# A change to a kernel

A Trainium2 kernel in raw Bass. Each change is traced through the code before it is run; then its result is given, and at the end why.

## The inputs

From the reference program:

~~~python
kernel_name = 'mk_hybrid_d1_jaxref_r8_5d40c2'
~~~

The reference program's inputs, by name, type and shape:

~~~text
L0_attn_a_x: float32 [16, 512, 128]
L0_attn_a_wq: float32 [128, 128]
L0_attn_a_wk: float32 [128, 128]
L0_attn_a_wv: float32 [128, 128]
L0_attn_a_wo: float32 [128, 128]
L0_attn_a_gn_w: float32 [128]
L0_attn_a_gn_b: float32 [128]
L0_attn_b_omega: float32 [128]
L0_attn_b_log_gamma: float32 [128]
L0_attn_b_dt: float32 []
L0_attn_b_W_psi: float32 [256, 128]
L0_attn_b_b_psi: float32 [256]
L0_attn_b_W_phi: float32 [256, 128]
L0_attn_b_b_phi: float32 [256]
L0_attn_b_W_gate: float32 [128, 128]
L0_attn_b_b_gate: float32 [128]
L0_ffn_ln1_w: float32 [128]
L0_ffn_ln1_b: float32 [128]
L0_ffn_ln2_w: float32 [128]
L0_ffn_ln2_b: float32 [128]
L0_ffn_w_qkv: float32 [128, 384]
L0_ffn_b_qkv: float32 [384]
L0_ffn_w_o: float32 [128, 128]
L0_ffn_b_o: float32 [128]
L0_ffn_w_gate: float32 [128, 8]
L0_ffn_w1: float32 [8, 128, 512]
L0_ffn_b1: float32 [8, 512]
L0_ffn_w2: float32 [8, 512, 128]
L0_ffn_b2: float32 [8, 128]
~~~

## The kernel

This version passes the check below. Parts that the changes do not touch are left out, as marked.

~~~python
from contextlib import ExitStack
import numpy as np
import concourse.bass as bass
from concourse import mybir
F32 = mybir.dt.float32
F32R = mybir.dt.float32r
I32 = mybir.dt.int32
U32 = mybir.dt.uint32
ALU = mybir.AluOpType
ACT = mybir.ActivationFunctionType
AX_X = mybir.AxisListType.X
B, T, C = 16, 512, 128
P = 128
TT = T // P
NH = 16
DH = C // NH
G = 4
NG = NH // G
# ... lines 19 to 21 left out
NE, NHID = 8, 512
HC = NHID // P
# ... lines 24 to 35 left out
def shape_constants():
    lo, hi = np.log(np.float32(1.0 - 0.999)), np.log(np.float32(1.0 - 0.9))
    gammas = (1.0 - np.exp(np.linspace(float(lo), float(hi), NH).astype(np.float32))).astype(np.float32)
# ... lines 39 to 55 left out
    return {
# ... lines 57 to 63 left out
        "c_experts": np.tile(np.arange(NE, dtype=np.float32), (P, TT)),
# ... lines 65 to 68 left out
        self.sem, self.per = sem, per
    def at(self, run, k):
        return run * self.per + k
def build(nc, a, out):
    with ExitStack() as ctx:
# ... lines 74 to 82 left out
        experts = sb("experts", [P, TT, NE])
# ... lines 84 to 93 left out
        w_gate = sb("w_gate", [P, NE])
        w1_hi = sb("w1_hi", [P, NE, NHID], F32R)
        w1_lo = sb("w1_lo", [P, NE, NHID], F32R)
        b1 = sb("b1", [P, NE * HC])
        w2 = sb("w2", [P, NE * HC, P])
        b2 = sb("b2", [NE, P])
# ... lines 100 to 112 left out
        with nc.sbuf_tensor("qk_hi", [P, 2, T], F32R) as qk_hi, nc.sbuf_tensor("qk_lo", [P, 2, T], F32R) as qk_lo:
# ... lines 114 to 116 left out
        val = sb("val", [P, TT * NH * (DH + 1) + HR])
        val_heads = val[:, 0:TT * NH * (DH + 1)].rearrange("p (t h r) -> p t h r", t=TT, h=NH)
        Qs = sb("Qs", [P, NG, T], F32R)
        Km = sb("Km", [P, NH, T], F32R)
# ... lines 121 to 123 left out
        qk_f = head_out[:, 0:2, :]
# ... lines 125 to 127 left out
        stat = sb("stat", [P, 8, 6])
        mv = sb("mv", [P, 8, 2])
        small = sb("small", [P, 8, 8])
        gn = sb("gn", [P, 6, NG])
        zn = probs[:, 0, 0, :].rearrange("p (t c) -> p t c", t=TT)
        hid = sb("hid", [P, 2, HC, T])
        tn = hid[:, 1, 2, :].rearrange("p (t c) -> p t c", t=TT)
        tT = hid[:, 1, 3, :]
# ... lines 136 to 138 left out
        t_hi = sb("t_hi", [P, T], F32R)
        t_lo = sb("t_lo", [P, T], F32R)
        logits = sb("logits", [P, TT, NE])
# ... lines 142 to 145 left out
        hot = sb("hot", [P, 2, TT, NE])
        we = sb("we", [P, TT, NE])
        weT = sb("weT", [NE, T])
# ... lines 149 to 155 left out
        sig = qk_f[:, 0, :]
        phi = probs[:, 0, 0:2, :].rearrange("p a t -> p (a t)").rearrange("p (t e) -> p t e", t=TT)
        Hn = probs[:, 1, 0:2, :].rearrange("p a (t c) -> p a t c", t=TT)
        bank = [ctx.enter_context(nc.psum_tensor(f"bank{i}", [P, T], F32)) for i in range(8)]
# ... lines 160 to 164 left out
        O_BANK, H_BANK = 5, 6
# ... lines 166 to 173 left out
        def signal(name, per):
            s = sem(name)
            sems.append(s)
            signals[name] = Signal(s, per)
            return signals[name]
        x_in = [sem("x_in"), sem("x1_in")]
        sems.extend(x_in)
        stored_it = sem("stored_it")
        sems.append(stored_it)
        vec_step = sem("vec_step")
        sems.append(vec_step)
        normed = signal("normed", 1)
        normT = signal("normT", 1)
# ... lines 187 to 193 stand in the diff
        k_kept = signal("k_kept", NG)
        k_kept_v = signal("k_kept_v", 0)
        r_scores = signal("r_scores", 3 * NH)
        r_diag = signal("r_diag", NH)
        r_rest = signal("r_rest", 2 * NH)
        r_summed = signal("r_summed", NG)
        r_kept = signal("r_kept", NG)
        gn_local = signal("gn_local", 2)
        gn_mean = signal("gn_mean", 2)
        gn_done = signal("gn_done", NG)
        r_out = signal("r_out", 1)
        a_scores = signal("a_scores", NH * TT)
        a_max = signal("a_max", NH * TT)
        a_qm = signal("a_qm", NG)
        a_qm_kept = signal("a_qm_kept", NG)
        a_scoresT = signal("a_scoresT", NH * TT)
        a_exp = signal("a_exp", NH * TT)
        a_pv = signal("a_pv", NG * TT)
        a_kept = signal("a_kept", NG)
        a_outT = signal("a_outT", NG)
        a_ctx = signal("a_ctx", NG)
# ... lines 215 to 226 stand in the diff
        m_gap_exp = signal("m_gap_exp", 1)
        m_we = signal("m_we", 1)
        m_weT = signal("m_weT", 1)
        m_weT_kept = signal("m_weT_kept", 1)
        m_bias = signal("m_bias", 1)
        m_hid = signal("m_hid", NE * HC)
        m_gelu = signal("m_gelu", NE * HC)
        m_out = signal("m_out", NE)
        m_acc = signal("m_acc", NE + 1)
        s_normed = signal("s_normed", 1)
        s_normT = signal("s_normT", 1)
        s_aT = signal("s_aT", 1)
        s_proj = signal("s_proj", 3)
# ... lines 240 to 244 left out
        with nc.Block() as block:
            loads = []
            @block.sync
            def _(sp):
                def load(dst, src):
                    loads.append(1)
                    sp.dma_start(dst, src).then_inc(loaded, 16)
                load(ident[:], a["c_identity"])
                load(hid[:, 0, :, :].rearrange("p c t -> p (c t)"), a["c_spread"])
                load(probs[:, :, :, :].rearrange("p a g t -> p (a g) t")[:, 0:NE, :],
                     a["L0_ffn_w1"].rearrange("e d h -> d e h"))
                load(qk_decay[:, 0, :], a["c_q_decay"])
                load(qk_decay[:, 1, :], a["c_k_decay"])
                load(causal[:], a["c_causal"])
                load(average[:], a["c_average"])
                load(ones_row[:], a["c_ones_row"])
                load(experts[:].rearrange("p t e -> p (t e)"), a["c_experts"])
                load(h[:, 0].rearrange("p t c -> p (t c)"), a["c_time"])
                for i, n in enumerate(("wq", "wk", "wv")):
                    load(w_ret[:, i, :], a["L0_attn_a_" + n])
                load(w_qkv[:].rearrange("p a n -> p (a n)"), a["L0_ffn_w_qkv"])
                for i in range(2):
                    load(b_qk[:, i:i + 1], a["L0_ffn_b_qkv"][C * i:C * (i + 1)].rearrange("(p o) -> p o", o=1))
                load(b_v[:], a["L0_ffn_b_qkv"][2 * C:3 * C].partition_broadcast(P))
                load(b_o[:], a["L0_ffn_b_o"].partition_broadcast(P))
                load(b_phi[:], a["L0_attn_b_b_phi"].partition_broadcast(P))
                load(w_o[:], a["L0_ffn_w_o"])
                for i, n in enumerate(("ln1_w", "ln1_b", "ln2_w", "ln2_b")):
                    load(ln_wb[:, i:i + 1], a["L0_ffn_" + n].rearrange("(p o) -> p o", o=1))
                load(w_gate[:], a["L0_ffn_w_gate"])
                load(b1[:], a["L0_ffn_b1"])
                load(w2[:], a["L0_ffn_w2"].rearrange("e (c p) n -> p (e c) n", p=P))
                load(b2[:], a["L0_ffn_b2"])
                load(w_psi[:], a["L0_attn_b_W_psi"])
                load(w_sgate[:], a["L0_attn_b_W_gate"])
                load(w_phi[:], a["L0_attn_b_W_phi"])
                load(b_psi[:], a["L0_attn_b_b_psi"])
                load(small[:, 0, 0:1], a["L0_attn_b_b_gate"].rearrange("(p o) -> p o", o=1))
                load(small[:, 1, 0:1], a["L0_attn_b_omega"].rearrange("(p o) -> p o", o=1))
                load(small[:, 2, 0:1], a["L0_attn_b_log_gamma"].rearrange("(p o) -> p o", o=1))
                load(small[:, 3, 0:1], a["L0_attn_b_dt"].partition_broadcast(P))
                sp.wait_ge(setup_step, 1)
                for g in range(G):
                    rows = slice(HR * g, HR * g + DH)
                    load(wo_ret[rows, :, :],
                         a["L0_attn_a_wo"].rearrange("(t g d) n -> g d t n", g=G, d=DH)[g])
                    load(gn_w[rows, :], a["L0_attn_a_gn_w"][g])
                    load(gn_b[rows, :], a["L0_attn_a_gn_b"][g])
                sp.wait_ge(loaded, 16 * len(loads))
            n_loads = len(loads)
            @block.vector
            def _(dve):
                done = [0]
                def link(ins):
                    done[0] += 1
                    ins.then_inc(setup_step, 1)
                    dve.wait_ge(setup_step, done[0])
# ... lines 302 to 312 left out
                w1_f = probs[:, :, :, :].rearrange("p a g t -> p (a g) t")[:, 0:NE, :]
                link(dve.tensor_copy(w1_hi[:], w1_f))
                link(dve.tensor_tensor(w1_lo[:], w1_f, w1_hi[:].bitcast(F32), ALU.subtract))
                dve.tensor_scalar(nb_sgate[:], small[:, 0, 0:1], -1.0, None, ALU.mult)
                link(dve.tensor_scalar(small[:, 4, 0:1], small[:, 3, 0:1], -1.0, None, ALU.mult))
                link(dve.tensor_tensor(small[:, 4, 0:1], small[:, 4, 0:1], small[:, 3, 0:1], ALU.max))
                ang, turns, red = h[:, 0].rearrange("p t c -> p (t c)"), aT[:], tT
                link(dve.tensor_scalar(ang, ang, small[:, 1, 0:1], small[:, 4, 0:1], ALU.mult, ALU.mult))
# ... lines 321 to 329 left out
                y, e, f = small[:, 6, 0:1], small[:, 6, 1:2], small[:, 6, 2:3]
                link(dve.tensor_tensor(y, small[:, 5, 0:1], small[:, 4, 0:1], ALU.mult))
# ... lines 332 to 337 left out
                for _ in range(8):
# ... lines 339 to 341 left out
                link(dve.tensor_scalar(rate[:], rate[:], e, None, ALU.add))
            @block.scalar
            def _(act):
                act.wait_ge(loaded, 16 * n_loads)
                act.activation(small[:, 5, 0:1], small[:, 2, 0:1], ACT.Exp).then_inc(setup_act, 1)
                act.wait_ge(setup_step, 14)
                act.activation(sin_t[:], tT, ACT.Sin).then_inc(setup_act, 1)
                act.activation(cos_t[:], tT, ACT.Sin, scale=0.5).then_inc(setup_act, 1)
        FRONT_OF_RET = (0, 2)
        FRONT_OF_ATT = (1, 3, 4, 5)
        def keys_before(m):
            return sum(NG if k in FRONT_OF_RET else 1 for k in range(m))
        def keys_shared(m, t):
# ... lines 355 to 370 stand in the diff
            cells = CELLS[other] + CELLS["att"]
            assert sum(counts) == CELLS["moe"]
            return counts + [0] * (cells - len(counts))
        def interleave(lane1, lane2, window, first):
            for count in beside(window):
                next(lane1)
                if moe_of(window, first):
                    for _ in range(count):
                        next(lane2)
        def both_lanes(stage, moe, first):
            for window in range(len(WINDOWS)):
                lane1 = (cell for kind, n in WINDOWS[window] for cell in stage(kind, n))
                m = moe_of(window, first)
                interleave(lane1, moe(*m) if m else iter(()), window, first)
        def newton_rsqrt(dve, link, v, tmp1, y):
            link(dve.tensor_scalar(y.bitcast(I32), v.bitcast(I32), 1, None, ALU.logical_shift_right))
            link(dve.tensor_scalar(y.bitcast(I32), y.bitcast(I32), -1.0, RSQRT_MAGIC, ALU.mult, ALU.add))
            for _ in range(3):
                link(dve.tensor_tensor(tmp1, y, y, ALU.mult))
                link(dve.scalar_tensor_tensor(tmp1, tmp1, 0.5, v, ALU.mult, ALU.mult))
                link(dve.scalar_tensor_tensor(y, tmp1, -1.5, y, ALU.add, ALU.mult))
        def layer_norm(dve, link, dst, src, st, means, tiny, dst2=None):
            for t in range(TT):
                last = dve.bn_stats(st[:, t, :], src[:, t, :])
            link(last)
            for t in range(TT):
                last = dve.bn_aggr(means[:, t, :], st[:, t, :])
            link(last)
            n = 2 * TT if dst2 is not None else TT
            v, tmp1, y = tiny[:, 0, 0:n], tiny[:, 1, 0:n], tiny[:, 2, 0:n]
            last = dve.tensor_scalar(v[:, 0:TT], means[:, 0:TT, 1], EPS, None, ALU.add)
            if dst2 is not None:
# ... lines 403 to 413 stand in the diff
                    last = pe.transpose(dst[:, t * P:(t + 1) * P], src[:, t, :], ident[:])
                return last
            def heads_kept(m, n_groups):
                pe.wait_ge(q_kept.sem, q_kept.at(m, n_groups))
                pe.wait_ge(k_kept.sem, k_kept.at(m, n_groups))
                pe.wait_ge(k_kept_v.sem, keys_before(m) + (n_groups if m in FRONT_OF_RET else 1))
            def spread_heads(m, t):
                behind = t - (2 if m in FRONT_OF_RET else 1)
                if behind >= 0:
                    heads_kept(m, behind + 1)
                for side in range(2):
                    dst = bank[spread_bank(m, t, side)]
                    pe.matmul(dst[:], spread[:, 2 * side, t, :], qk_hi[:, side, :], start=True, stop=False)
                    pe.matmul(dst[:], spread[:, 2 * side + 1, t, :], qk_lo[:, side, :],
                              start=False, stop=True).then_inc(spread_ready.sem, 1)
            def front(m, w):
                yield
                pe.wait_ge(normed.sem, normed.at(m, 1))
                transposes(bank[0], z_next if m in FRONT_OF_RET else zn).then_inc(normT.sem, 1)
                yield
                pe.wait_ge(aT_ready.sem, aT_ready.at(m, 1))
                for i in range(2):
                    pe.matmul(bank[1 + i][:], w[:, i, :], aT[:], start=True, stop=True).then_inc(qkv_ready.sem, 1)
                for t in range(TT):
                    last = pe.matmul(bank[3][:, t * P:(t + 1) * P], aT[:, t * P:(t + 1) * P],
# ... lines 439 to 445 stand in the diff
                at = (kt * NH + head) * (DH + 1)
                return val[:, at:at + HR]
            def retention(n):
                m = FRONT_OF_RET[n]
                yield from front(m, w_ret)
                for t in range(1, NG):
                    spread_heads(m, t)
                    yield
                pe.wait_ge(v_ready.sem, v_ready.at(m, 1))
                heads_kept(m, NG)
                def scores_bank(u):
                    back = u - R_BANKS
                    if back >= 0:
# ... lines 459 to 463 left out
                def head_scores(head):
                    def product(dst, kt, queries):
                        return pe.matmul(dst, Km[:, head, P * kt:P * (kt + 1)], Qs[:, head // G, queries],
                                         start=True, stop=True)
                    dst = scores_bank(3 * head)
                    for kt in range(TT):
                        last = product(dst[:, P * kt:P * (kt + 1)], kt, slice(P * kt, P * (kt + 1)))
                    last.then_inc(r_scores.sem, 1)
                    dst = scores_bank(3 * head + 1)
                    product(dst[:, 0:T - P], 0, slice(P, T)).then_inc(r_scores.sem, 1)
                    dst = scores_bank(3 * head + 2)
                    product(dst[:, 0:2 * P], 1, slice(2 * P, T))
                    product(dst[:, 2 * P:3 * P], 2, slice(3 * P, T)).then_inc(r_scores.sem, 1)
# ... lines 477 to 494 left out
                for head in range(NH):
# ... lines 496 to 503 left out
                pe.matmul(bank[0][:, 0:2 * NG], average[:], mv[:, 0:NG, :].rearrange("p t s -> p (t s)"),
# ... lines 505 to 517 left out
            def attention(n):
                m = FRONT_OF_ATT[n]
# ... lines 520 to 526 left out
                def queries_with_max(t):
# ... lines 528 to 530 left out
                    pe.matmul(bank[QM_BANK][:], spread[:, 0, t, :], qk_hi[:, 0, :], start=True, stop=False)
                    pe.matmul(bank[QM_BANK][:], spread[:, 1, t, :], qk_lo[:, 0, :], start=False, stop=False)
# ... lines 533 to 564 left out
                if moe_of(n, first):
                    pe.wait_ge(m_acc.sem, m_acc.at(moe_of(n, first)[0], NE + 1))
# ... lines 567 to 571 left out
                for step in range(NG * TT):
# ... lines 573 to 575 left out
                    for g in range(G):
# ... lines 577 to 581 left out
                        if step + LEAD < NH:
# ... lines 583 to 592 left out
                yield
                pe.wait_ge(a_ctx.sem, a_ctx.at(n, NG))
                transposes(bank[0], ctxt).then_inc(a_ctxT.sem, 1)
                yield
                pe.wait_ge(a_ctxT_kept.sem, a_ctxT_kept.at(n, 1))
                for tt in range(TT):
                    last = pe.matmul(bank[1][:, P * tt:P * (tt + 1)], ctxT[:, P * tt:P * (tt + 1)],
                                     w_o[:], start=True, stop=True)
                last.then_inc(a_proj.sem, 1)
                yield
            def scan(n):
                yield
                pe.wait_ge(s_normed.sem, s_normed.at(n, 1))
                transposes(bank[0], z_next).then_inc(s_normT.sem, 1)
                yield
                pe.wait_ge(s_aT.sem, s_aT.at(n, 1))
                pe.matmul(bank[3][:], w_sgate[:], aT[:], start=True, stop=True).then_inc(s_proj.sem, 1)
                for i in range(2):
                    pe.matmul(bank[1 + i][:], w_psi[:, P * i:P * (i + 1)], aT[:],
                              start=True, stop=True).then_inc(s_proj.sem, 1)
                yield
                pe.wait_ge(s_u.sem, s_u.at(n, 2))
                for tt in range(TT):
                    last = pe.matmul(bank[1 + tt // 2][:, 2 * P * (tt % 2):2 * P * (tt % 2 + 1)],
                                     aT[:, P * tt:P * (tt + 1)], w_phi[:], start=True, stop=True)
                last.then_inc(s_phi.sem, 1)
                yield
                yield
                yield
                for i in range(2):
                    pe.wait_ge(s_h.sem, s_h.at(n, i + 1))
                    for tt in range(TT):
                        last = pe.transpose(bank[3 + i][:, P * tt:P * (tt + 1)],
                                            U[i][:, P * tt:P * (tt + 1)], ident[:])
                    last.then_inc(s_hT.sem, 1)
                yield
# ... lines 629 to 634 stand in the diff
                yield
                pe.wait_ge(m_tT.sem, m_tT.at(r, 1))
                for tt in range(TT):
                    last = pe.matmul(bank[O_BANK][:, NE * tt:NE * (tt + 1)], tT[:, P * tt:P * (tt + 1)],
# ... lines 639 to 644 stand in the diff
                    last = pe.transpose(bank[O_BANK][0:NE, P * tt:P * (tt + 1)], we[:, tt, :], ident[:])
                last.then_inc(m_weT.sem, 1)
                yield
                pe.wait_ge(m_weT_kept.sem, m_weT_kept.at(r, 1))
                for tt in range(TT):
# ... lines 650 to 656 stand in the diff
                        pe.wait_ge(m_gelu.sem, m_gelu.at(r, HC * (e + 1)))
                        pe.wait_ge(m_acc.sem, m_acc.at(r, e + 1))
                    for tt in range(TT // 2 * half, TT // 2 * (half + 1)):
                        for c in range(HC):
                            last = pe.matmul(bank[O_BANK][:, P * tt:P * (tt + 1)],
                                             hid[:, e % 2, c, P * tt:P * (tt + 1)],
# ... lines 663 to 684 stand in the diff
            if only_moe:
                for _ in experts_stage(*only_moe):
                    pass
            else:
                both_lanes(lambda kind, n: {"ret": retention, "att": attention, "scan": scan}[kind](n),
                           experts_stage, first)
        def scalar_program(act, first, only_moe=None):
            def keep_heads(m, t):
                act.wait_ge(spread_ready.sem, spread_ready.at(m, 2 * t + 1))
                act.copy(Qs[:, t, :], bank[spread_bank(m, t, 0)][:]).then_inc(q_kept.sem, 1)
                act.wait_ge(spread_ready.sem, spread_ready.at(m, 2 * t + 2))
                for g in range(0, G // 2 if keys_shared(m, t) else G):
                    rows = slice(HR * g, HR * (g + 1))
# ... lines 698 to 700 left out
            def front(m, n):
                yield
                act.wait_ge(normT.sem, normT.at(m, 1))
                if m in FRONT_OF_RET:
# ... lines 705 to 709 left out
                if m not in FRONT_OF_RET:
                    for i in range(2):
                        act.wait_ge(qkv_ready.sem, qkv_ready.at(m, i + 1))
                        act.activation(qk_f[:, i, :], bank[1 + i][:], ACT.Identity,
# ... lines 714 to 717 left out
            def retention(n):
                m = FRONT_OF_RET[n]
# ... lines 720 to 726 left out
                for head in range(NH):
# ... lines 728 to 743 left out
            def attention(n):
                m = FRONT_OF_ATT[n]
# ... lines 746 to 778 left out
            def scan(n):
                yield
                act.wait_ge(s_normT.sem, s_normT.at(n, 1))
                act.copy(aT[:], bank[0][:]).then_inc(s_aT.sem, 1)
                yield
                act.wait_ge(s_proj.sem, s_proj.at(n, 1))
                act.activation(sig, bank[3][:], ACT.Exp, bias=nb_sgate[:], scale=-1.0).then_inc(s_gexp.sem, 1)
                yield
                for _ in range(6):
                    yield
            def experts_stage(r, s, layer):
                yield
                act.wait_ge(m_normT.sem, m_normT.at(r, 1))
                act.activation(tT, bank[O_BANK][:], ACT.Identity,
                               bias=ln_wb[:, 3:4], scale=ln_wb[:, 2:3]).then_inc(m_tT.sem, 1)
                yield
# ... lines 795 to 803 stand in the diff
                        act.wait_ge(m_hid.sem, m_hid.at(r, i + 1))
                        if c == 0 and e >= 2:
                            act.wait_ge(m_out.sem, m_out.at(r, e - 1))
# ... lines 807 to 815 stand in the diff
                for _ in experts_stage(*only_moe):
                    pass
            else:
                both_lanes(lambda kind, n: {"ret": retention, "att": attention, "scan": scan}[kind](n),
                           experts_stage, first)
        def vector_program(dve, first, only_moe=None):
            steps = [0]
            def link(ins):
                steps[0] += 1
                ins.then_inc(vec_step, 1)
                dve.wait_ge(vec_step, steps[0])
            def keep_keys(m, t):
                dve.wait_ge(spread_ready.sem, spread_ready.at(m, 2 * t + 2))
                for g in range(G // 2, G):
                    rows = slice(HR * g, HR * (g + 1))
                    last = dve.tensor_scalar(Km[rows, G * t + g, :], bank[spread_bank(m, t, 1)][rows, :],
                                             ones_row[rows, :], None, ALU.add)
                last.then_inc(k_kept_v.sem, 1)
            def norm_ahead(window):
                kind, s = WINDOWS[window][0]
                if kind == "ret":
                    dve.wait_ge(x_in[s], 16)
                else:
                    dve.wait_ge(m_acc.sem, m_acc.at(moe_of(1 + s, first)[0], NE + 1))
                done = normed if kind == "ret" else s_normed
# ... lines 841 to 847 stand in the diff
                yield
                for i in range(2):
                    if m in FRONT_OF_RET:
                        dve.wait_ge(qkv_ready.sem, qkv_ready.at(m, i + 1))
# ... lines 852 to 860 stand in the diff
                    dve.tensor_copy(val_heads[:, :, :, 0:DH], src).then_inc(v_ready.sem, 1)
                else:
                    for t in range(TT):
                        last = dve.tensor_tensor(val_heads[:, t, :, 0:DH], src[:, t],
                                                 b_v[:].rearrange("p (h d) -> p h d", h=NH), ALU.add)
                    last.then_inc(v_ready.sem, 1)
                yield
                keep_keys(m, 0)
                yield
            def retention(n):
                m = FRONT_OF_RET[n]
                yield from front(m, n)
                for t in range(1, NG):
                    keep_keys(m, t)
                    yield
                for head in range(NH):
                    t, g = head // G, head % G
                    if g == 0 and t >= 2:
                        dve.wait_ge(r_kept.sem, r_kept.at(n, t - 1))
                        dve.bn_stats(stat[:, t - 2, :], head_out[:, t - 2, :])
# ... lines 881 to 886 left out
                for t in (NG - 2, NG - 1):
                    dve.wait_ge(r_kept.sem, r_kept.at(n, t + 1))
                    last = dve.bn_stats(stat[:, t, :], head_out[:, t, :])
                link(last)
                yield
                for t in range(NG):
                    last = dve.bn_aggr(mv[:, t, :], stat[:, t, :])
# ... lines 894 to 897 left out
                link(dve.tensor_tensor(gn[:, 2, :], mv[:, 0:NG, 0], gn[:, 0, :], ALU.subtract))
# ... lines 899 to 901 left out
                v = small[:, 0, 0:NG]
                link(dve.scalar_tensor_tensor(v, gn[:, 1, :], EPS, bank[1][:, 0:NG], ALU.add, ALU.add))
                newton_rsqrt(dve, link, v, small[:, 1, 0:NG], gn[:, 3, :])
                link(dve.tensor_tensor(gn[:, 4, :], gn[:, 3, :], gn_w[:], ALU.mult))
                link(dve.tensor_tensor(small[:, 0, 0:NG], gn[:, 0, :], gn[:, 4, :], ALU.mult))
                link(dve.tensor_tensor(gn[:, 5, :], gn_b[:], small[:, 0, 0:NG], ALU.subtract))
# ... lines 908 to 915 left out
            def attention(n):
                m, s = FRONT_OF_ATT[n], n % 2
# ... lines 918 to 928 left out
                def normalise(t):
# ... lines 930 to 936 left out
                    dst = ctxt[:, :, C // NG * t:C // NG * (t + 1)].rearrange("p q (g d) -> p q g d", g=G)
                    dve.tensor_tensor(dst, src[:, :, :, 0:DH], rden[:].unsqueeze(3).broadcast_to([P, TT, G, DH]),
# ... lines 939 to 942 left out
                for step in range(NG * TT):
                    t, kt = step // TT, step % TT
                    if step + LEAD < NH:
# ... lines 946 to 948 left out
                    if step + LEAD == NH and n + 1 < len(WINDOWS):
# ... lines 950 to 956 left out
                dve.tensor_tensor(hf, bank[1][:], hf, ALU.add).then_inc(a_h.sem, 1)
                yield
            def scan(n):
# ... lines 960 to 976 left out
                link(dve.tensor_tensor(rot[1], W[0], W[1], ALU.subtract))
# ... lines 978 to 985 left out
                dve.tensor_tensor(U[0], tmp[0], tmp[1], ALU.subtract).then_inc(s_h.sem, 1)
# ... lines 987 to 995 left out
                for i in range(2):
                    for t in range(TT):
                        last = dve.bn_stats(stat[:, TT * i + t, :], bank[3 + i][:, P * t:P * (t + 1)])
                link(last)
                for j in range(2 * TT):
                    last = dve.bn_aggr(mv[:, j, :], stat[:, j, :])
                link(last)
                v, t1, y = small[:, 0, :], small[:, 1, :], small[:, 2, :]
                link(dve.tensor_scalar(v, mv[:, :, 1], TINY, None, ALU.add))
                newton_rsqrt(dve, link, v, t1, y)
                link(dve.tensor_tensor(y, y, mv[:, :, 1], ALU.mult))
# ... lines 1007 to 1009 left out
                for i in range(2):
                    for t in range(TT):
                        j = TT * i + t
                        last = dve.tensor_scalar(Hn[:, i, t, :], bank[3 + i][:, P * t:P * (t + 1)],
                                                 mv[:, j, 0:1], y[:, j:j + 1], ALU.subtract, ALU.mult)
                link(last)
                for i in range(2):
                    last = dve.tensor_tensor(Hn[:, i], Hn[:, i], phi[:, :, P * i:P * (i + 1)], ALU.mult)
                link(last)
                link(dve.tensor_tensor(Hn[:, 0], Hn[:, 0], Hn[:, 1], ALU.add))
                link(dve.tensor_tensor(xs, xs, Hn[:, 0], ALU.add))
                yield
            def experts_stage(r, s, layer):
                if not (layer == 1 and s == 1):
                    dve.wait_ge(a_h.sem, a_h.at(s + 2 * layer, 1))
                layer_norm(dve, link, tn, h[:, s], m_stat, m_mv, m_small).then_inc(m_normed.sem, 1)
# ... lines 1026 to 1033 stand in the diff
                    last = dve.max(top[:, t, :], logits[:, t, :])
                link(last)
                for t in range(TT):
                    last = dve.max_index(top_i[:, t, :], top[:, t, :], logits[:, t, :])
                dve.tensor_tensor(gw[:, 0, :], top[:, :, 1], top[:, :, 0], ALU.subtract).then_inc(m_gap.sem, 1)
                yield
                dve.wait_ge(m_gap.sem, m_gap.at(r, 1))
                link(dve.tensor_copy(top_f[:], top_i[:]))
                for k in range(2):
                    last = dve.tensor_tensor(hot[:, k], experts[:],
                                             top_f[:, :, k:k + 1].broadcast_to([P, TT, NE]), ALU.is_equal)
                dve.wait_ge(m_gap_exp.sem, m_gap_exp.at(r, 1))
                link(last)
# ... lines 1047 to 1049 left out
                for k in range(2):
                    last = dve.tensor_tensor(hot[:, k], hot[:, k],
                                             gw[:, 2 + k, :].unsqueeze(2).broadcast_to([P, TT, NE]), ALU.mult)
# ... lines 1053 to 1055 left out
                dve.wait_ge(m_weT.sem, m_weT.at(r, 1))
                dve.tensor_copy(weT[:], bank[O_BANK][0:NE, :]).then_inc(m_weT_kept.sem, 1)
                yield
                dve.wait_ge(m_bias.sem, m_bias.at(r, 1))
                if not (layer == 1 and s == 1):
                    dve.wait_ge(a_xh.sem, a_xh.at(s + 2 * layer, 1))
                xf = x[:, s].rearrange("p t c -> p (t c)")
                dve.tensor_tensor(xf, bank[O_BANK][:], xf, ALU.add).then_inc(m_acc.sem, 1)
                yield
                def weigh(e):
                    dve.wait_ge(m_out.sem, m_out.at(r, e + 1))
                    dve.wait_ge(m_acc.sem, m_acc.at(r, e + 1))
                    for t in range(TT):
# ... lines 1069 to 1080 stand in the diff
            if only_moe:
                for _ in experts_stage(*only_moe):
                    pass
# ... lines 1084 to 1095 stand in the diff
            def tokens(dram, b):
                return dram[b].rearrange("(t p) c -> p t c", p=P)
            sp.dma_start(x[:, 0], tokens(a["x"], 2 * pair)).then_inc(x_in[0], 16)
            if not first:
                sp.wait_ge(m_acc.sem, m_acc.at(0, NE + 1))
                sp.dma_start(tokens(out, 2 * pair - 1), x[:, 1]).then_inc(stored_it, 16)
                sp.wait_ge(stored_it, 16)
            sp.dma_start(x[:, 1], tokens(a["x"], 2 * pair + 1)).then_inc(x_in[1], 16)
            sp.wait_ge(m_acc.sem, m_acc.at(3 - int(first), NE + 1))
            sp.dma_start(tokens(out, 2 * pair), x[:, 0]).then_inc(stored_it, 16)
            sp.wait_ge(stored_it, 16 if first else 32)
        def restart():
            nums = sorted(s.num for s in sems)
            assert nums == list(range(nums[0], nums[-1] + 1))
            nc.all_engine_barrier(sems_to_clear=range(nums[0], nums[-1] + 1))
        def one_pair(pair, first):
            with nc.Block() as block:
                @block.sync
                def _(sp):
# ... lines 1115 to 1121 stand in the diff
                @block.scalar
                def _(act):
                    scalar_program(act, first)
                @block.vector
                def _(dve):
                    vector_program(dve, first)
            restart()
        one_pair(0, True)
        with nc.Fori(1, B // 2) as pair:
# ... lines 1131 to 1136 stand in the diff
            @block.scalar
            def _(act):
                scalar_program(act, False, last_moe)
            @block.vector
            def _(dve):
                vector_program(dve, False, last_moe)
            @block.sync
            def _(sp):
                sp.wait_ge(m_acc.sem, m_acc.at(0, NE + 1))
                sp.dma_start(out[B - 1].rearrange("(t p) c -> p t c", p=P), x[:, 1]).then_inc(stored_it, 16)
                sp.wait_ge(stored_it, 16)
_TRANSPOSED = ("L0_attn_a_wq", "L0_attn_a_wk", "L0_attn_a_wv", "L0_attn_a_wo",
               "L0_attn_b_W_psi", "L0_attn_b_W_phi", "L0_attn_b_W_gate")
def kernel(**inputs):
# ... lines 1151 to 1173 left out
    return r.results[0]["out"]
~~~

## The check

Each version is built for the chip and then run in the instruction-level simulator with its race detector on. The run must end, and the outputs must be finite and agree with the reference within bounds. A version can fail by a data race, a semaphore race, a deadlock, NaN or inf, wrong values, a read of memory that it has not written, or a refusal by the build. The simulator fills memory that was never written with NaN and refuses most reads of bytes that still belong to an earlier tile.

## Change 1, to the kernel above

~~~diff
--- before.py
+++ after.py
@@ -187,7 +187,9 @@
         aT_ready = signal("aT_ready", 1)
         qkv_ready = signal("qkv_ready", 3)
         qk_biased = signal("qk_biased", 2)
-        qk_split = signal("qk_split", 2)
+        q_hi = signal("q_hi", 1)
+        q_split = signal("q_split", 1)
+        k_split = signal("k_split", 1)
         v_ready = signal("v_ready", 1)
         spread_ready = signal("spread_ready", 8)
         q_kept = signal("q_kept", NG)
@@ -215,12 +217,14 @@
         a_ctxT = signal("a_ctxT", 1)
         a_ctxT_kept = signal("a_ctxT_kept", 1)
         a_proj = signal("a_proj", 1)
+        a_z = signal("a_z", 1)
         a_zb = signal("a_zb", 1)
         a_h = signal("a_h", 1)
         a_xh = signal("a_xh", 1)
         m_normed = signal("m_normed", 1)
         m_normT = signal("m_normT", 1)
         m_tT = signal("m_tT", 1)
+        m_hi = signal("m_hi", 1)
         m_split = signal("m_split", 1)
         m_logits = signal("m_logits", 1)
         m_gap = signal("m_gap", 1)
@@ -355,16 +359,16 @@
             return m in FRONT_OF_RET or t == 0
         def spread_bank(m, t, side):
             return ((X_BANK, 2), (0, 1))[t % 2 if m in FRONT_OF_RET else 0][side]
-        CELLS = {"ret": 7 + NH + 5, "att": 4 + G + 1 + NG * TT + 3, "scan": 9, "moe": 6 + NE + 2 * NE}
+        CELLS = {"ret": 7 + NH + 5, "att": 4 + G + 1 + NG * TT + 3, "scan": 9, "moe": 6 + 3 * (NE - 1) + 2}
         WINDOWS = ((("ret", 0), ("att", 0)), (("ret", 1), ("att", 1)),
                    (("scan", 0), ("att", 2)), (("scan", 1), ("att", 3)))
         def moe_of(window, first):
             if first and window == 0:
                 return None
             return window - int(first), (1, 0, 1, 0)[window], (1, 0, 0, 1)[window]
-        RET_BESIDE = [1] * 6 + [0] + [1, 1, 1, 1, 1, 1, 1, 1, 1, 1, 1, 1, 1, 0, 0, 0] + [1, 1, 1, 1, 1]
-        SCAN_BESIDE = [1, 1, 1, 2, 2, 3, 2, 2, 2]
-        ATT_BESIDE = {"ret": [2, 1, 1, 1, 1, 0, 0, 0], "scan": [3, 2, 2, 2, 1, 2, 1, 1]}
+        RET_BESIDE = [1, 0, 1, 1, 1, 1, 1] + [1, 1, 1, 0] * 4 + [2, 2, 1, 0, 0]
+        SCAN_BESIDE = [1, 0, 1, 1, 2, 3, 2, 2, 2]
+        ATT_BESIDE = {"ret": [3, 1, 1, 1], "scan": [3, 2, 2, 2, 2, 2, 1, 1]}
         def beside(window):
             other = WINDOWS[window][0][0]
             counts = (RET_BESIDE if other == "ret" else SCAN_BESIDE) + ATT_BESIDE[other]
@@ -403,11 +407,13 @@
                 last = dve.tensor_scalar(v[:, TT:n], means[:, 0:TT, 1], 1.0 + EPS, EPS * EPS, ALU.mult, ALU.add)
             link(last)
             newton_rsqrt(dve, link, v, tmp1, y)
-            for k, to in enumerate((dst, dst2) if dst2 is not None else (dst,)):
+            results = []
+            for k, to in ((1, dst2), (0, dst)) if dst2 is not None else ((0, dst),):
                 for t in range(TT):
                     last = dve.tensor_scalar(to[:, t, :], src[:, t, :], means[:, t, 0:1],
                                              y[:, TT * k + t:TT * k + t + 1], ALU.subtract, ALU.mult)
-            return last
+                results.append(last)
+            return results if dst2 is not None else last
         def tensor_program(pe, first, only_moe=None):
             def transposes(dst, src):
                 for t in range(TT):
@@ -439,7 +445,8 @@
                                      w[:, 2, :], start=True, stop=True)
                 last.then_inc(qkv_ready.sem, 1)
                 yield
-                pe.wait_ge(qk_split.sem, qk_split.at(m, 2))
+                pe.wait_ge(q_split.sem, q_split.at(m, 1))
+                pe.wait_ge(k_split.sem, k_split.at(m, 1))
                 spread_heads(m, 0)
                 yield
             def values(kt, head):
@@ -629,6 +636,17 @@
                 yield
                 yield
             def experts_stage(r, s, layer):
+                def hidden(e):
+                    for c in range(HC):
+                        i = e * HC + c
+                        if i >= 2:
+                            pe.wait_ge(m_gelu.sem, m_gelu.at(r, i - 1))
+                        cols = slice(P * c, P * (c + 1))
+                        dst = bank[H_BANK + i % 2]
+                        pe.matmul(dst[:], w1_hi[:, e, cols], t_hi[:], start=True, stop=False)
+                        pe.matmul(dst[:], w1_hi[:, e, cols], t_lo[:], start=False, stop=False)
+                        pe.matmul(dst[:], w1_lo[:, e, cols], t_hi[:], start=False,
+                                  stop=True).then_inc(m_hid.sem, 1)
                 yield
                 pe.wait_ge(m_normed.sem, m_normed.at(r, 1))
                 transposes(bank[O_BANK], tn).then_inc(m_normT.sem, 1)
@@ -639,6 +657,8 @@
                                      w_gate[:], start=True, stop=True)
                 last.then_inc(m_logits.sem, 1)
                 yield
+                pe.wait_ge(m_split.sem, m_split.at(r, 1))
+                hidden(0)
                 yield
                 pe.wait_ge(m_we.sem, m_we.at(r, 1))
                 for tt in range(TT):
@@ -650,7 +670,6 @@
                     last = pe.matmul(bank[O_BANK][:, P * tt:P * (tt + 1)], weT[:, P * tt:P * (tt + 1)],
                                      b2[:], start=True, stop=True)
                 last.then_inc(m_bias.sem, 1)
-                pe.wait_ge(m_split.sem, m_split.at(r, 1))
                 yield
                 def output(e, half):
                     if half == 0:
@@ -663,22 +682,12 @@
                                              w2[:, e * HC + c, :], start=(c == 0), stop=(c == HC - 1))
                     if half == 1:
                         last.then_inc(m_out.sem, 1)
-                for e in range(NE):
-                    for c in range(HC):
-                        i = e * HC + c
-                        if i >= 2:
-                            pe.wait_ge(m_gelu.sem, m_gelu.at(r, i - 1))
-                        cols = slice(P * c, P * (c + 1))
-                        dst = bank[H_BANK + i % 2]
-                        pe.matmul(dst[:], w1_hi[:, e, cols], t_hi[:], start=True, stop=False)
-                        pe.matmul(dst[:], w1_hi[:, e, cols], t_lo[:], start=False, stop=False)
-                        pe.matmul(dst[:], w1_lo[:, e, cols], t_hi[:], start=False,
-                                  stop=True).then_inc(m_hid.sem, 1)
-                    yield
-                    if e:
-                        for half in range(2):
-                            output(e - 1, half)
-                            yield
+                for e in range(1, NE):
+                    hidden(e)
+                    yield
+                    for half in range(2):
+                        output(e - 1, half)
+                        yield
                 for half in range(2):
                     output(NE - 1, half)
                     yield
@@ -795,9 +804,6 @@
                 yield
                 act.wait_ge(m_gap.sem, m_gap.at(r, 1))
                 act.activation(gw[:, 1, :], gw[:, 0, :], ACT.Exp).then_inc(m_gap_exp.sem, 1)
-                yield
-                yield
-                yield
                 for e in range(NE):
                     for c in range(HC):
                         i = e * HC + c
@@ -807,9 +813,8 @@
                         act.activation(hid[:, e % 2, c, :], bank[H_BANK + i % 2][:],
                                        ACT.Gelu_apprx_tanh, bias=b1[:, i:i + 1]).then_inc(m_gelu.sem, 1)
                     yield
-                    if e:
-                        yield
-                        yield
+                    yield
+                    yield
                 yield
                 yield
             if only_moe:
@@ -841,7 +846,9 @@
                 layer_norm(dve, link, z_next, x[:, s], stat, mv, small).then_inc(done.sem, 1)
             def front(m, s):
                 if m not in FRONT_OF_RET:
-                    layer_norm(dve, link, z, x[:, s], stat, mv, small, zn).then_inc(normed.sem, 1)
+                    twice, once = layer_norm(dve, link, z, x[:, s], stat, mv, small, zn)
+                    twice.then_inc(normed.sem, 1)
+                    once.then_inc(a_z.sem, 1)
                 elif s == 0:
                     norm_ahead(0)
                 yield
@@ -852,9 +859,13 @@
                         link(dve.tensor_tensor(qk_f[:, i, :], bank[1 + i][:], qk_decay[:, i, :], ALU.mult))
                     else:
                         dve.wait_ge(qk_biased.sem, qk_biased.at(FRONT_OF_ATT.index(m), i + 1))
-                    link(dve.tensor_copy(qk_hi[:, i, :], qk_f[:, i, :]))
-                    dve.tensor_tensor(qk_lo[:, i, :], qk_f[:, i, :], qk_hi[:, i, :].bitcast(F32),
-                                      ALU.subtract).then_inc(qk_split.sem, 1)
+                    high = dve.tensor_copy(qk_hi[:, i, :], qk_f[:, i, :])
+                    if i == 0:
+                        high.then_inc(q_hi.sem, 1)
+                    else:
+                        link(high)
+                        dve.tensor_tensor(qk_lo[:, 1, :], qk_f[:, 1, :], qk_hi[:, 1, :].bitcast(F32),
+                                          ALU.subtract).then_inc(k_split.sem, 1)
                 dve.wait_ge(qkv_ready.sem, qkv_ready.at(m, 3))
                 src = bank[3][:].rearrange("p (t h d) -> p t h d", t=TT, h=NH)
                 if m in FRONT_OF_RET:
@@ -1026,8 +1037,7 @@
                 yield
                 yield
                 dve.wait_ge(m_tT.sem, m_tT.at(r, 1))
-                link(dve.tensor_copy(t_hi[:], tT))
-                dve.tensor_tensor(t_lo[:], tT, t_hi[:].bitcast(F32), ALU.subtract).then_inc(m_split.sem, 1)
+                dve.tensor_copy(t_hi[:], tT).then_inc(m_hi.sem, 1)
                 dve.wait_ge(m_logits.sem, m_logits.at(r, 1))
                 link(dve.tensor_copy(logits[:].rearrange("p t e -> p (t e)"), bank[O_BANK][:, 0:TT * NE]))
                 for t in range(TT):
@@ -1069,12 +1079,11 @@
                         last = dve.scalar_tensor_tensor(x[:, s, t, :], bank[O_BANK][:, P * t:P * (t + 1)],
                                                         we[:, t, e:e + 1], x[:, s, t, :], ALU.mult, ALU.add)
                     last.then_inc(m_acc.sem, 1)
-                for e in range(NE):
-                    yield
-                    if e:
-                        yield
-                        weigh(e - 1)
-                        yield
+                for e in range(1, NE):
+                    yield
+                    yield
+                    weigh(e - 1)
+                    yield
                 yield
                 weigh(NE - 1)
                 yield
@@ -1084,12 +1093,27 @@
             else:
                 both_lanes(lambda kind, n: {"ret": retention, "att": attention, "scan": scan}[kind](n),
                            experts_stage, first)
-        def pool_program(pool):
+        def pool_program(pool, first, only_moe=None):
+            def split_tokens(r):
+                pool.wait_ge(m_hi.sem, m_hi.at(r, 1))
+                pool.tensor_tensor(t_lo[:], tT, t_hi[:].bitcast(F32), ALU.subtract).then_inc(m_split.sem, 1)
+            if only_moe:
+                split_tokens(only_moe[0])
+                return
+            def split_queries(m):
+                pool.wait_ge(q_hi.sem, q_hi.at(m, 1))
+                pool.tensor_tensor(qk_lo[:, 0, :], qk_f[:, 0, :], qk_hi[:, 0, :].bitcast(F32),
+                                   ALU.subtract).then_inc(q_split.sem, 1)
             for n in range(4):
                 s = n % 2
-                pool.wait_ge(normed.sem, normed.at(FRONT_OF_ATT[n], 1))
+                if WINDOWS[n][0][0] == "ret":
+                    split_queries(FRONT_OF_RET[n])
+                if moe_of(n, first):
+                    split_tokens(moe_of(n, first)[0])
+                pool.wait_ge(a_z.sem, a_z.at(n, 1))
                 pool.tensor_tensor(h[:, s], z[:], b_o[:].unsqueeze(1).broadcast_to([P, TT, C]),
                                    ALU.add).then_inc(a_zb.sem, 1)
+                split_queries(FRONT_OF_ATT[n])
                 pool.wait_ge(a_h.sem, a_h.at(n, 1))
                 pool.tensor_tensor(x[:, s], x[:, s], h[:, s], ALU.add).then_inc(a_xh.sem, 1)
         def sync_program(sp, pair, first):
@@ -1115,7 +1139,7 @@
                     sync_program(sp, pair, first)
                 @block.gpsimd
                 def _(pool):
-                    pool_program(pool)
+                    pool_program(pool, first)
                 @block.tensor
                 def _(pe):
                     tensor_program(pe, first)
@@ -1131,6 +1155,9 @@
             one_pair(pair, False)
         last_moe = (0, 1, 1)
         with nc.Block() as block:
+            @block.gpsimd
+            def _(pool):
+                pool_program(pool, False, last_moe)
             @block.tensor
             def _(pe):
                 tensor_program(pe, False, last_moe)
~~~

### Trace

1. The diff, in order.
 - Signals: `qk_split` (per 2) becomes `q_hi`, `q_split`, `k_split`; `a_z` and `m_hi` are new, all with per 1.
 - `CELLS["moe"]` and the `*_BESIDE` tables.
 - `layer_norm`: writes `dst2` before `dst` and returns both last instructions.
 - PE `front`: waits on `q_split` and `k_split`.
 - PE `experts_stage`: `hidden(e)` is factored out, `hidden(0)` moves before the `m_we` work, and the `m_split` wait moves with it (banks 6, 7).
 - ACT: three yields go, and each expert has three cells.
 - DVE: `normed`/`a_z`; the query low part and `t_lo` leave DVE; the weigh loop starts at 1.
 - Pool: `split_tokens`, `split_queries`, the `a_z` wait, and a program in the final block.

2. Cell totals. moe = 6 + 3*7 + 2 = 29. `RET_BESIDE`: 6 + 12 + 5 = 23 over 7 + 16 + 5 = 28 cells; with `[3, 1, 1, 1]` = 6 this gives 29. `SCAN_BESIDE`: 1+0+1+1+2+3+2+2+2 = 14 over 9 cells; its attention part 3+2+2+2+2+2+1+1 = 15, again 29. `assert sum(counts) == CELLS["moe"]` holds.

3. Do the generators have 29 yields each? PE: six through the bias, 7*3, then 2. ACT: three before the gap exp, 8*3 = 24, then 2. DVE: two before `m_tT`, one after `m_gap`, one in the unprinted tail after the one-hot work, one after `weT`, one after the bias, then 21 and 2. That DVE split relies on one yield in left-out lines 1053 to 1055, which the passing total of 6 + 8 + 14 + 2 = 30 requires. All are 29, so no `next` runs out.

4. Can the new cell order deadlock? Cell 4: PE waits `m_split`, then `hidden(0)`; from i=2 it waits `m_gelu` at i-1. ACT in cell 4 does the gap exp first (`m_gap` comes from DVE cell 3), then gelus on `m_hid`. DVE in cell 4 waits `m_gap_exp`. There is no cycle. Cell 5: the `we` transpose needs `m_we` from DVE cell 4. Cell 6: the bias needs `weT_kept` from DVE cell 5. Cell 7: `hidden(1)` and gelu e=1. Cells 8 and 9: `output(0, ·)`, `weigh(0)` in cell 9. Cell 10: gelu e=2 waits `m_out` 1, made in cell 9. Last: `output(7,0)` in 28, `output(7,1)` and `weigh(7)` in 29. Every need points to the same or an earlier cell.

5. Pool is in order: can its sequence block? Window with retention: `split_queries(ret)`, `split_tokens`, `a_z`, `split_queries(att)`, `a_h`. DVE gives `q_hi` in retention cell 2, when only one moe cell has run (counts 1, 0), and `m_hi` in moe cell 3, at retention cell 3. That order matches Pool's. PE needs `m_split` at retention cell 4. In the scan windows Pool starts at `split_tokens`; `a_z` comes only in attention. With `first` in window 0, `moe_of` is None and tokens are skipped. `a_xh` of the previous window follows its `a_h`, before the next window's splits. No cycle.

6. Thresholds. `q_hi.at(m,1)` = m+1; Pool meets m = 0, 1, 2, 3, 4, 5 through n = 0..3, and DVE's fronts run in that order. `q_split` has one incrementer (Pool), `k_split` one (DVE), `a_z` n+1 likewise. `m_split` r runs 0..2 in the first pair and 0..3 later; the final block uses r=0 after `restart`. The new signals join `sems`, so they are cleared with the rest.

7. Pool's query split. It writes `qk_lo[:, 0, :]` and reads `qk_f[:, 0, :]` and `qk_hi[:, 0, :]`. Is `qk_hi` ready? `high.then_inc(q_hi.sem, 1)` is on the copy itself; in a retention front `qk_f` was linked before it, and in attention DVE had waited `qk_biased`. Could an earlier PE matmul still read `qk_lo`? DVE waited on `qkv_ready`, or ACT did before `qk_biased`; PE increments that after all earlier spread matmuls, and the Trainium skill's TensorE page has MATMULs complete in program order. Could someone overwrite `qk_f[:,0]` (`head_out`, `sig`) while Pool reads? Head outputs come from PE scores, and PE spreads only after `q_split`; the next front also sits behind PE. Ordered. K keeps its DVE `link(high)` and signals `k_split` after its own subtract.

8. Token split. `t_hi` is signalled by `m_hi`; Pool then writes `t_lo` from `tT`. The earlier `t_lo` readers on PE finished before the last `m_out`, which DVE waited for before this stage's norm. `tT` is `hid[:, 1, 3, :]`: does gelu e=1 overwrite it while Pool reads? That gelu waits on `m_hid` 8, and PE issued `hidden(0)` only after `m_split`. Closed. Gelu e=0 writes `hid[:, 0]`, whose last reader was the previous stage's `output(6)`, covered by the same chain.

9. Banks. `hidden(0)` now lands in retention cell 4, while the spread cells still run; formerly it came at cell 7, after them. Does `X_BANK` collide with 6 or 7? Its value is left out. But `spread_bank` uses `X_BANK` for attention t=0 too, in attention cell 3 of the scan windows, where the old table `[3, 2, 2, 2, ...]` already ran experts through banks 5 to 7, with no wait ordering the two. A shared bank would have raced there. The front's other banks are 0 to 3, scan's 0 to 4. In the previous window's attention, users of 6 and 7 are ordered by `a_h` before `m_normed`. PE's `m_acc` wait in attention comes after the cells that get moe counts, at most eight, as in the old table.

10. `layer_norm`: loop `((1, dst2), (0, dst))` gives `results` = [zn's last, z's last]; `twice, once` matches, and `TT * k` still picks the right `y` columns. PE reads `zn` after `normed`; Pool reads `z` after `a_z`. Single-output callers still get an instruction. z is now written while PE may transpose; whether `z` aliases anything is left out, and no printed line suggests it.

11. Legality. GpSimd `tensor_tensor` here has only SBUF operands of 128 partitions, so the skill's bar on PSUM for GpSimd is kept. An F32R output from GpSimd is new: the Trainium skill does not say. No tensor grows.

12. Forecast: no fault found. The riskiest access is Pool's `t_lo` subtract reading `tT` inside the `hid` buffer that gelu later fills; `pe.wait_ge(m_split.sem, m_split.at(r, 1))` before `hidden(0)` closes it. The remaining doubt is the F32R output on GpSimd and unseen aliases. The version should pass.

Verdict before the run: it passes the check (chance of passing: 86 in 100).

### Result

The version failed with a data race.

~~~text
PsumBankConflict: PSUM bank conflict (core 0): PE WRITE(bank1) and the earlier DVE READ(bank1) both use PSUM bank 1, partitions 0-31, and nothing orders them: the earlier instruction is DVE instruction #281 and engine PE is only synchronized with DVE instructions through #280.
Prior Instruction I-5273 : DVE TensorTensor wait:S[a_proj]>=1 out=[dt.float32@h_set:[[1024, 128], [1, 512]]] in=[dt.float32@bank1_set:[[512, 128], [1, 512]], dt.float32@h_set:[[1024, 128], [1, 512]]] op=AluOpType.add  update:S[a_h]++1
Current Instruction I-1082 :  PE Matmult wait:S[aT_ready]>=3 out=[dt.float32@bank1_set:[[512, 128], [1, 512]]] in=[dt.float32@aT_set:[[512, 128], [1, 512]], dt.float32@w_ret_set:[[384, 128], [1, 128]]] start_tensor_calc=True stop_tensor_calc=True tile_size=(128, 128) tile_position=(0, 0)  update:S[qkv_ready]++1
~~~

## Trying a fix

The message sets PE's `bank[1 + i]` matmul in `front`, waiting `aT_ready` for 3 (m=2, the second retention), against DVE #281, the residual add that reads `bank[1]` and increments `a_h`. PE knows DVE only through #280. Its `aT_ready` wait does not cover that add: the norm behind it is likely issued by `norm_ahead` during the preceding attention. The cover was the expert lane: DVE waits `a_h` before the norm that gives `m_normed`, which PE waits for in expert cell 2. The old `RET_BESIDE` ran that cell before retention cell 3; the new `[1, 0, 1, ...]` runs it after. `SCAN_BESIDE` has the same slip before scan's writes to banks 1 and 2. PE needs its own `a_h` wait before those writes: count 1 for the second retention, n + 2 for scan n. This keeps the new tables.

~~~diff
--- before.py
+++ after.py
@@ -439,4 +439,6 @@
                 yield
                 pe.wait_ge(aT_ready.sem, aT_ready.at(m, 1))
+                if m == FRONT_OF_RET[1]:
+                    pe.wait_ge(a_h.sem, a_h.at(0, 1))
                 for i in range(2):
                     pe.matmul(bank[1 + i][:], w[:, i, :], aT[:], start=True, stop=True).then_inc(qkv_ready.sem, 1)
@@ -614,4 +616,5 @@
                 yield
                 pe.wait_ge(s_aT.sem, s_aT.at(n, 1))
+                pe.wait_ge(a_h.sem, a_h.at(n + 1, 1))
                 pe.matmul(bank[3][:], w_sgate[:], aT[:], start=True, stop=True).then_inc(s_proj.sem, 1)
                 for i in range(2):
~~~

Each wait puts PE behind the preceding window's read of `bank[1]`. That `a_h` needs `a_proj` and Pool's `a_zb`, both issued from the earlier window, so no cycle arises. The counts are 1, then 2 and 3 in the scans; the first retention starts after a barrier and needs none. What remains is a second fault hidden by the first: the delayed `z` write, F32R output on Pool, or an alias in left-out lines. Chance of passing: 80 in 100.

The patched version passed the check.

The run confirms that the two waits together pass the check; the scan wait was not tested alone, and the patched version was not run on a chip. It cures the fault: PE now waits for the bank 1 read itself. The new tables stay. Given up, in scan, is the overlap of that read with the bank 3 matmul, before which the wait stands although the read is of bank 1. The place of the `norm_ahead` call is in left-out lines; that PE lacks the order in the second retention is shown by the message, while for scan it is inferred.

## Why change 1 failed

The rule that decides the case is in the Trainium skill's PSUM page: a TensorE write and a VectorE read in one bank and quadrant must be ordered. Before the change the order was borrowed from the expert lane, whose `m_normed` wait on PE stood behind `dve.wait_ge(a_h.sem, ...)`; no wait in the second retention's front supplied it, as the message shows. PE's printed waits in scan before its first writes to banks 1 and 2 name only `s_normed` and `s_aT`, and whether these cover the read rests on left-out lines. A chip is exposed too: with a collision error, mostly with wrong data, if the two accesses overlap, and with wrong data alone if the matmul overwrites bank 1 before the add has read it. Whether either happens depends on timing.

The trace in hindsight. Step 2 only totalled the tables: "`assert sum(counts) == CELLS["moe"]` holds." Step 4 walked the new order for deadlock alone. Step 9 noted "The front's other banks are 0 to 3" but compared them only with 6 and 7. No step asked which waits the second count, 1 turned 0, had placed before the front's bank 1 and 2 writes. The printed `interleave` and the waits in the experts' first cells were enough to ask it.

Cell numbers were off as well. With counts 1, 0, 1, 1, 1, moe cells 2, 3 and 4 sit beside lane cells 3, 4 and 5. So `m_hi` comes at retention cell 4 and `hidden(0)` at cell 5, not 3 and 4 as steps 5 and 9 say. Before the change `hidden(0)` was moe cell 7, which the 0 after the old `[1] * 6` puts at retention cell 8; step 9's cell 7 is still a spread cell. PE's `front` issues `spread_heads(m, 0)` in its fourth cell, so the attention spread of step 9 is in cell 4, not 3; the old table gives that cell a count of 2, so the comparison there stands. DVE's front has two yields before its `qkv_ready` loop, so `q_hi` falls in cell 3, not 2. The order `q_hi` before `m_hi` still holds.

To carry over. When a change moves one lane's cells against another's on the same engine, list the waits in each moved cell and check whether a later write in the other lane, here to a PSUM bank another engine still reads, relied on them.
